# A change to a kernel

A Trainium2 kernel in Tile for eight cores. Each change is traced through the code before it is run; then its result is given, and at the end why.

## The inputs

From the reference program:

~~~python
kernel_name = 'mk_conv_preact_d2_conv_nchw256_r2_78ec61'
_drawn_inputs = setup_float32
def setup_float32(seed: int=0):
    np.random.seed(seed)
    _w = jnp.asarray
    def _rec_inputs():
        import jax
        import jax.numpy as jnp
        _gk = jax.random.key(0)
        x = -0.0003929 + 0.9999 * jax.random.normal(jax.random.fold_in(_gk, 1), (16, 128, 32, 32), jnp.float32)
        return x
    x = _rec_inputs()
    def _L0_conv_setup():
        import math
        import jax, jax.numpy as jnp
        from jax import lax
        import numpy as np
        DN = ('NCHW', 'OIHW', 'NCHW')
        key = jax.random.key(0)
        k0, k1, k2, k3, k4, k5 = jax.random.split(key, 6)
        n, c, h, w = (16, 128, 32, 32)
        x = jax.random.normal(k0, (n, c, h, w), jnp.float32)
        b1 = math.sqrt(3.0 / h)
        p1 = jax.random.uniform(k1, (h, c // 8), jnp.float32, -b1, b1)
        p3 = jax.random.normal(k2, (c, 1, 9, 9), jnp.float32) * 0.05
        p4 = jax.random.normal(k3, (c, 4, 5, 1), jnp.float32) * 0.05
        b5 = math.sqrt(3.0 / (c * w // 8))
        p5 = jax.random.uniform(k4, (c // 8, w, 1, 3 * c), jnp.float32, -b5, b5)
        p6 = jax.random.normal(k5, (c, 1, 1, 3), jnp.float32) * 0.3
        return {'x': x, 'p1': p1, 'p3': p3, 'p4': p4, 'p5': p5, 'p6': p6}
    _L0_conv_all = _L0_conv_setup()
    _L0_conv_in = {k: v for k, v in _L0_conv_all.items() if k in ('p1', 'p3', 'p4', 'p5', 'p6')}
    del _L0_conv_all
    def _L1_conv_setup():
        import jax, jax.numpy as jnp
        import numpy as np
        BN_EPS = 1e-05
        def _haar_details(x):
            B, C, H, W = x.shape
            xb = x.reshape(B, C, H // 2, 2, W // 2, 2)
            p = xb[:, :, :, 0, :, 0]
            q = xb[:, :, :, 0, :, 1]
            r = xb[:, :, :, 1, :, 0]
            s = xb[:, :, :, 1, :, 1]
            cH = (p + q - r - s) * 0.5
            cV = (p - q + r - s) * 0.5
            cD = (p - q - r + s) * 0.5
            return (cH, cV, cD)
        key = jax.random.key(0)
        k1, k2 = jax.random.split(key)
        B, C, H, W = (8, 128, 64, 64)
        x = jax.random.normal(k1, (B, C, H, W), dtype=jnp.float32)
        conv_w = jax.random.normal(k2, (C, 4 * C), dtype=jnp.float32) * (1.0 / np.sqrt(4 * C))
        gamma = jnp.ones((C,), dtype=jnp.float32)
        beta = jnp.zeros((C,), dtype=jnp.float32)
        return {'x': x, 'conv_w': conv_w, 'gamma': gamma, 'beta': beta}
    _L1_conv_all = _L1_conv_setup()
    _L1_conv_in = {k: v for k, v in _L1_conv_all.items() if k in ('conv_w', 'gamma', 'beta')}
    del _L1_conv_all
    return {'x': x, 'L0_conv_p1': _L0_conv_in['p1'], 'L0_conv_p3': _L0_conv_in['p3'], 'L0_conv_p4': _L0_conv_in['p4'], 'L0_conv_p5': _L0_conv_in['p5'], 'L0_conv_p6': _L0_conv_in['p6'], 'L1_conv_conv_w': _L1_conv_in['conv_w'], 'L1_conv_gamma': _L1_conv_in['gamma'], 'L1_conv_beta': _L1_conv_in['beta']}
def setup_float32(seed=0):
    import zlib
    import numpy as np
    out = dict(_drawn_inputs(seed))
    spreads = {'L1_conv_gamma': (1.0, 0.2), 'L1_conv_beta': (0.0, 0.1)}
    factors = {}
    for name, (base, spread) in spreads.items():
        noise = np.random.default_rng([zlib.crc32(name.encode()), seed]).standard_normal(out[name].shape)
        drawn = base * np.exp(spread * noise) if base else spread * noise
        out[name] = jnp.asarray(drawn.astype(out[name].dtype))
    for name, factor in factors.items():
        out[name] = (out[name] * factor).astype(out[name].dtype)
    return out
def setup_inputs():
    return {k: jnp.asarray(v).astype(jnp.bfloat16) for k, v in setup_float32(0).items()}
~~~

## The kernel

This version passes the check below.

~~~python
import numpy as np
import ml_dtypes
from concourse import mybir
import concourse.bass as bass
from concourse.libnrt import PhysicalAddress, get_dma_mask_from_physical, logical_to_physical_core_id
BF = mybir.dt.bfloat16
F32 = mybir.dt.float32
ALU = mybir.AluOpType
ACTF = mybir.ActivationFunctionType
G = [list(range(8))]
def input_shard_spec():
    s = ("core_a", "core_b", "hbm")
    return {
        "L0_conv_p3": (s, None, None, None),
        "L0_conv_p4": (s, None, None, None),
        "L0_conv_p6": (s, None, None, None),
    }
C_DM, C_GM, C_ID, C_B4, C_IP = 0, 8, 136, 264, 392
C_W = 520
Z_3, Z_4, Z_MK, Z_MC = 0, 128, 256, 264
Z_W = 266
def _consts():
    t = np.zeros((128, C_W), np.float32)
    q = np.arange(128)
    t[:, C_ID:C_ID + 128] = np.eye(128)
    t[:, C_B4:C_B4 + 128] = 0.25 * (q[:, None] // 4 == q[None, :] // 4)
    c_ = q % 32
    t[:, C_DM:C_DM + 8] = (c_[:, None] == np.arange(8)[None, :])
    t[:, C_GM:C_GM + 128] = -1.0 / 4096 * ((q[:, None] // 64 == c_[None, :] // 4) & (c_[None, :] < 8))
    t[:, C_IP:C_IP + 128] = np.eye(128).reshape(128, 8, 2, 8).transpose(0, 1, 3, 2).reshape(128, 128)
    z = np.zeros((128, Z_W), np.float32)
    z3 = z[:, Z_3:Z_3 + 128].reshape(128, 4, 2, 16)
    z4 = z[:, Z_4:Z_4 + 128].reshape(128, 4, 2, 16)
    for c in range(2):
        for e in range(16):
            eh, el = divmod(e, 4)
            for e1 in range(16):
                dy, dz = e1 - e + 4, e1 - e + 2
                if 0 <= dy < 9:
                    z3[32 * el + c * 9 + dy, eh, c, e1] = 1.0
                if 0 <= dz < 5:
                    z4[32 * el + c * 5 + dz, eh, c, e1] = 1.0
    mk = q[:, None] // 16 == np.arange(8)[None, :]
    mc = (q[:, None] // 16) % 2 == np.arange(2)[None, :]
    z = np.concatenate([z3.reshape(128, 128), z4.reshape(128, 128), mk, mc], axis=1)
    return t.astype(ml_dtypes.bfloat16), z.astype(ml_dtypes.bfloat16)
def kernel(tc, ins, outs):
    nc = tc.nc
    out = outs[0]
    x = ins["x"]
    p1, p3, p4, p5, p6 = (ins["L0_conv_" + k] for k in ("p1", "p3", "p4", "p5", "p6"))
    conv_w, gamma, beta = (ins["L1_conv_" + k] for k in ("conv_w", "gamma", "beta"))
    V, S, P, T = nc.vector, nc.scalar, nc.gpsimd, nc.tensor
    SP, ACT = mybir.EngineType.SP, mybir.EngineType.Activation
    pid = nc.sync.partition_id()
    _c, _z = _consts()
    ctab = nc.inline_tensor(_c, "ctab")
    ztab = nc.inline_tensor(_z, "ztab")
    ENG = mybir.EngineType
    with tc.sbuf_pool(name="sb", bufs=1) as sb, tc.psum_pool(name="ps", bufs=7) as ps, \
            tc.manual_schedule(engines={ENG.PE, ENG.Activation, ENG.DVE, ENG.Pool, ENG.SP}):
        def pst(name):
            return ps.tile([128, 512], F32, name=name, tag="ps")
        wz = sb.tile([128, 512], BF, name="wz")
        V.memset(wz[:], 0.0)
        pwm = ps.tile([128, 512], F32, name="pwm", tag="pwm", bufs=1)
        def warm_pe(n, w=512):
            for _ in range(n):
                T.matmul(pwm[:, 0:w], lhsT=wz[:, 0:128], rhs=wz[:, 0:w], start=True, stop=True)
        warm_pe(5)
        cst = sb.tile([128, C_W], BF, name="cst")
        zt = sb.tile([128, Z_W], BF, name="zt")
        p1b = sb.tile([128, 32], BF, name="p1b")
        p3d = sb.tile([128, 2, 4, 4, 15], BF, name="p3d")
        p4d = sb.tile([128, 4, 32], BF, name="p4d")
        p3r = sb.tile([18, 8, 9], BF, name="p3r")
        p4r = sb.tile([10, 32], BF, name="p4r")
        xa = sb.tile([128, 2, 17, 64], BF, name="xa")
        xb = sb.tile([128, 2, 1024], BF, name="xb")
        p5s = sb.tile([128, 4, 384], BF, name="p5s")
        p6b = sb.tile([128, 2, 3], BF, name="p6b")
        Wd = sb.tile([128, 512], BF, name="Wd")
        gb_ = sb.tile([128, 2], BF, name="gb_")
        V.memset(p4d[:], 0.0)
        V.memset(p3d[:], 0.0)
        nc.scalar.dma_start(out=p3r[:], in_=p3.rearrange("(b c) o dy dx -> (c o dy) b dx", c=2))
        nc.scalar.dma_start(out=zt[:], in_=ztab[:, :])
        nc.scalar.dma_start(out=p4r[:], in_=p4.rearrange("co (pr ci) dz o -> (ci dz o) (co pr)", ci=2))
        P.dma_start(out=p1b[:], in_=p1.rearrange("(hh hp) e -> hh (hp e)", hp=2).unsqueeze(0).broadcast_to([8, 16, 32]))
        for h in range(2):
            P.dma_start(out=p6b[:, h, :], in_=p6[8 * h:8 * h + 8].rearrange("c a b k -> c (a b k)").unsqueeze(0).broadcast_to([16, 8, 3]))
        def load_xa(h):
            src = x[:, bass.ds(pid * 16 + 8 * h, 8), :, :].rearrange("n c (hh hp) w -> (c hh) n (hp w)", hp=2)
            nc.sync.dma_start(out=xa[:, h, 0:16, :], in_=src)
        load_xa(0)
        nc.sync.dma_start(out=cst[:, 0:C_ID], in_=ctab[:, 0:C_ID])
        load_xa(1)
        p5v = p5.rearrange("e (jj w) o f -> jj w e (o f)", jj=4)
        for jj in range(4):
            nc.sync.dma_start(out=p5s[:, jj, :], in_=p5v[jj])
        nc.sync.dma_start(out=cst[:, C_ID:C_W], in_=ctab[:, C_ID:C_W])
        for i in range(2):
            nc.sync.dma_start(out=xb[:, i, :], in_=x[bass.ds(pid * 2 + i, 1), :, :, :].rearrange("n c h w -> c (n h w)"))
        nc.sync.dma_start(out=Wd[:], in_=conv_w[:, :])
        nc.sync.dma_start(out=gb_[:, 0:1], in_=gamma.rearrange("(c o) -> c o", o=1))
        nc.sync.dma_start(out=gb_[:, 1:2], in_=beta.rearrange("(c o) -> c o", o=1))
        ident = cst[:, C_ID:C_ID + 128]
        identp = cst[:, C_IP:C_IP + 128]
        eps = sb.tile([128, 1], F32, name="eps")
        V.memset(eps[:], 1e-5)
        V.memset(xa[:, :, 16, :], 1.0)
        ceps = sb.tile([128, 2], F32, name="ceps")
        V.memset(ceps[:, 0:1], 0.0)
        V.memset(ceps[:, 1:2], -1e-5)
        nhalf = sb.tile([128, 1], F32, name="nhalf")
        V.memset(nhalf[:], -0.5)
        warm = sb.tile([128, 1], F32, name="warm")
        S.activation(warm[:], eps[:], ACTF.Sqrt, bias=0.0, scale=1.0)
        t1s = sb.tile([128, 8, 17, 10], BF, name="t1s")
        P.memset(t1s[:, :, :, 0:10:9], 0.0)
        T4w = sb.tile([128, 32, 4, 16], BF, name="T4w")
        P.memset(T4w[:], 0.0)
        t4f = sb.tile([128, 2, 568], BF, name="t4f")
        P.memset(t4f[:, :, 544:568], 0.0)
        masks = sb.tile([128, 2], F32, name="masks")
        gb = sb.tile([128, 2, 34, 32], BF, name="gb")
        P.memset(gb[:, :, 0, :], 0.0)
        P.memset(gb[:, :, 33, :], 0.0)
        us = sb.tile([128, 2, 386], BF, name="us")
        P.memset(us[:, :, 0:386:385], 0.0)
        for q in range(4):
            V.tensor_copy(p3d[32 * q:32 * q + 18, :, q, :, 3:12], p3r[:].rearrange("k (h b) t -> k h b t", h=2))
        V.tensor_copy(masks[:], zt[:, Z_MC:Z_MC + 2])
        P1x = sb.tile([128, 2, 4, 2, 16], BF, name="P1x")
        def h_taps():
            V.tensor_tensor(P1x[:].rearrange("p h b c e -> p h (b c) e"),
                            p1b[:].rearrange("p (h e) -> p h e", h=2).unsqueeze(2).broadcast_to([128, 2, 8, 16]),
                            zt[:, Z_MK:Z_MK + 8].unsqueeze(1).unsqueeze(3).broadcast_to([128, 2, 8, 16]),
                            ALU.mult)
            for q in range(4):
                V.tensor_copy(p4d[32 * q:32 * q + 10, q, :], p4r[:])
        T3c = sb.tile([128, 96, 16], BF, name="T3c")
        T3w = sb.tile([128, 96, 2, 16], BF, name="T3w")
        def t3_taps(bh):
            for ea in range(2):
                pt = pst("pt3")
                for e_ in range(2):
                    eb = 2 * ea + e_
                    for p in range(4):
                        T.matmul(pt[32 * p:32 * p + 32, 192 * e_:192 * e_ + 192], lhsT=zt[:, Z_3 + 32 * eb:Z_3 + 32 * eb + 32],
                                 rhs=p3d[:, bh].rearrange("p q b t -> p (q b) t")[:, :, p:p + 12], start=True, stop=True,
                                 tile_position=(0, 32 * p))
                (V.tensor_copy if ea or bh else S.copy)(T3c[:, 48 * bh:48 * bh + 48, 8 * ea:8 * ea + 8],
                                                           pt[:, 0:384].rearrange("q (e t) -> q t e", e=8))
        def t3_masks(bh):
            for c in range(2):
                V.tensor_scalar(T3w[:, 48 * bh:48 * bh + 48, c, :], T3c[:, 48 * bh:48 * bh + 48, :], masks[:, c:1 + c], None, ALU.mult)
        T4c = sb.tile([128, 32, 16], BF, name="T4c")
        def t4_taps():
            pt4 = pst("pt4")
            for eb in range(4):
                for q in range(4):
                    T.matmul(pt4[32 * q:32 * q + 32, 128 * eb:128 * eb + 128], lhsT=zt[:, Z_4 + 32 * eb:Z_4 + 32 * eb + 32],
                             rhs=p4d[:].rearrange("p q o -> p (q o)"), start=True, stop=True, tile_position=(0, 32 * q))
            S.copy(T4c[:], pt4[:].rearrange("q (e o) -> q o e", e=16))
            for h in range(2):
                for q in range(4):
                    (P if h or q < 2 else V).tensor_copy(T4w[32 * q:32 * q + 32, 16 * h:16 * h + 16, 3 - q, :],
                                                         T4c[32 * q:32 * q + 32, 16 * h:16 * h + 16])
        h_taps()
        t3_taps(0)
        red = sb.tile([128, 2, 16], BF, name="red")
        B4 = sb.tile([128, 128], F32, name="B4")
        B4n = sb.tile([128, 128], F32, name="B4n")
        Mw = sb.tile([128, 2, 16, 8], BF, name="Mw")
        D = sb.tile([128, 2, 3, 128], BF, name="D")
        def stat_matrices():
            P.tensor_copy(B4[:], cst[:, C_B4:C_B4 + 128])
        def channel_sums(h):
            with nc.allow_low_precision("sums of 64, averaged over 64 rows"):
                V.tensor_reduce(red[:, h, :], xa[:, h, 0:16, :], axis=mybir.AxisListType.X, op=ALU.add)
        def mean_weights(h, m):
            V.tensor_tensor(Mw[:, h], m.unsqueeze(2).broadcast_to([128, 16, 8]),
                            cst[:, C_DM:C_DM + 8].unsqueeze(1).broadcast_to([128, 16, 8]), ALU.mult)
        def channel_means(h):
            pg = pst("pg")
            T.matmul(pg[:, 0:16], lhsT=cst[:, C_GM:C_GM + 128], rhs=red[:, h, :], start=True, stop=True)
            return pg
        p6f = sb.tile([128, 2, 3], F32, name="p6f")
        def diag(h):
            for tap in range(3):
                P.tensor_scalar(D[:, h, tap, :], identp, p6f[:, h, tap:tap + 1], None, ALU.mult)
        st6 = sb.tile([128, 2, 2, 6], F32, name="st6")
        mv = sb.tile([128, 2, 2], F32, name="mv")
        mi = sb.tile([128, 2, 2], F32, name="mi")
        ri = sb.tile([128, 2, 3], F32, name="ri")
        def stats_h(i, h):
            V.bn_stats(out=st6[:, i, h, :], in_=xb[:, i, 512 * h:512 * h + 512])
        def stats_a(i):
            V.bn_aggr(out=mv[:, i, :], in_=st6[:, i].rearrange("p h k -> p (h k)"))
        def stats_e2(i):
            V.scalar_tensor_tensor(mv[:, i, 1:2], mv[:, i, 0:1], mv[:, i, 0:1], mv[:, i, 1:2], ALU.mult, ALU.add)
        pbs = []
        def stats_b(i):
            pg = pwm if i else pst("pg")
            T.matmul(pg[:, 0:2], lhsT=B4[:], rhs=mv[:, i, :], start=True, stop=True)
            pbs.append(pg)
        def stats_v1(i):
            V.scalar_tensor_tensor(mi[:, i, :], pbs[i][:, 0:2], -1.0, ceps[:], ALU.mult, ALU.add)
        def stats_v2(i):
            V.scalar_tensor_tensor(ri[:, i, 0:1], pbs[i][:, 0:1], mi[:, i, 0:1], mi[:, i, 1:2], ALU.mult, ALU.subtract)
        def stats_c(i):
            S.activation(ri[:, i, 0:1], ri[:, i, 0:1], ACTF.Sqrt, bias=0.0, scale=1.0)
        def norm_r(i):
            V.reciprocal(ri[:, i, 1:2], ri[:, i, 0:1])
        def normalize(i, lo, hi):
            V.tensor_scalar(gb[:, i, 1 + lo:1 + hi, :].rearrange("p a b -> p (a b)"), xb[:, i, 32 * lo:32 * hi], mi[:, i, 0:1],
                            ri[:, i, 1:2], ALU.add, ALU.mult)
        def norm_s(i):
            V.tensor_scalar(ri[:, i, 2:3], ri[:, i, 1:2], 1.0 / float(np.sqrt(384.0)), None, ALU.mult)
        i75 = sb.tile([128, 128], BF, name="i75")
        i25 = sb.tile([128, 128], BF, name="i25")
        ihp = sb.tile([128, 128], BF, name="ihp")
        ihm = sb.tile([128, 128], BF, name="ihm")
        def scaled_identities(ts):
            for t_, v_ in ts:
                S.activation(t_[:], ident, ACTF.Copy, scale=v_)
        t3s = sb.tile([128, 8, 17, 8], BF, name="t3s")
        t4s = t4f[:, :, 0:544].rearrange("q h (j n c) -> q h j n c", j=4, c=8)
        uone = sb.tile([128, 2, 384], BF, name="uone")
        t6s = sb.tile([128, 8, 2, 8, 3, 2], BF, name="t6s")
        def stage1(h):
            for k2 in range(2):
                pt = pst("pt1")
                for k in range(2):
                    for hp in range(2):
                        for p in range(4):
                            T.matmul(pt[32 * p:32 * p + 32, 136 * k:136 * k + 136],
                                     lhsT=P1x[:, hp, 2 * k2 + k, :, :].rearrange("q c e -> q (c e)"),
                                     rhs=xa[:, h, :, hp * 32 + p:hp * 32 + 32:4], start=(hp == 0), stop=(hp == 1),
                                     tile_position=(0, 32 * p))
                pr = 4 * h + 2 * k2
                S.copy(t1s[:, pr:pr + 2, :, 1:9].rearrange("q b n j -> q (b n) j"),
                       pt[:, 0:272].rearrange("q (n j) -> q n j", j=8))
        def stage3(h):
            for k2 in range(2):
                pt = pst("pt3b")
                for k in range(2):
                    pair = 4 * h + 2 * k2 + k
                    for d in range(3):
                        T.matmul(pt[:, 136 * k:136 * k + 136],
                                 lhsT=T3w[:, 12 * pair + 4 * d:12 * pair + 4 * d + 4, :, :].rearrange("q t c e -> q (t c e)"),
                                 rhs=t1s[:, pair, :, d:d + 8], start=(d == 0), stop=(d == 2))
                pr = 4 * h + 2 * k2
                S.copy(t3s[:, pr:pr + 2].rearrange("q b n j -> q (b n j)"), pt[:, 0:272])
        def stage4(h):
            for k2 in range(2):
                pt = pst("pt4b")
                for k in range(4):
                    co = 8 * h + 4 * k2 + k
                    for pr in range(2):
                        for jp in range(2):
                            T.matmul(pt[64 * jp:64 * jp + 64, 68 * k:68 * k + 68],
                                     lhsT=T4w[:, 2 * co + pr, :, :].rearrange("q p e -> q (p e)"),
                                     rhs=t3s[:, 2 * (co // 4) + pr, :, jp:8:2].rearrange("q n j -> q j n"),
                                     start=(pr == 0), stop=(pr == 1), tile_position=(0, 64 * jp))
                S.copy(t4s[:, h, :, :, 4 * k2:4 * k2 + 4].rearrange("q j n c -> q (j n) c"),
                       pt[:, 0:272].rearrange("q (c n) -> q n c", c=4))
        def stage5_one(h):
            pu1 = pst("pu1")
            for jj in range(4):
                T.matmul(pu1[32 * jj:32 * jj + 32, 0:384], lhsT=t4f[:, h, 136 * jj + 128:136 * jj + 160], rhs=p5s[:, jj, :],
                         start=True, stop=True, tile_position=(0, 32 * jj))
            return pu1
        def one_evac(h, pu1):
            S.copy(uone[:, h], pu1[:, 0:384])
        pus = []
        def stage5(h, js=range(4)):
            if 0 in js:
                pus.append(pst("pu"))
            for jj in js:
                T.matmul(pus[h][:, 0:384], lhsT=t4s[:, h, jj, 0:16, :].rearrange("q n c -> q (n c)"),
                         rhs=p5s[:, jj, :], start=(jj == 0), stop=False)
        def shift(h):
            pu = pus[h]
            T.matmul(pu[:, 0:384], lhsT=Mw[:, h].rearrange("q n c -> q (n c)"), rhs=uone[:, h], start=False, stop=True)
        def shift_evac(h):
            S.copy(us[:, h, 1:385], pus[h][:, 0:384])
        pt6s = []
        def stage6(h):
            for k in range(3):
                pt = pst("pt6")
                for tap in range(3):
                    T.matmul(pt[:, 0:128], lhsT=us[:, h, k + tap:k + tap + 382:3], rhs=D[:, h, tap, :],
                             start=(tap == 0), stop=(tap == 2))
                pt6s.append(pt)
        def stage6_evac(h):
            for k in range(3):
                S.copy(t6s[:, :, h, :, k, :], pt6s[3 * h + k][:, 0:128].rearrange("p (s c i) -> p s c i", s=8, c=8))
        Wt = sb.tile([128, 5, 128], BF, name="Wt")
        pws = []
        def l1_weights():
            pw = pst("pw")
            T.matmul(pw[:, 0:128], lhsT=Wd[:, 0:128], rhs=ident, start=True, stop=True)
            pws.append(pw)
            pw = pst("pw")
            signs = [(1, 1, 1), (1, -1, -1), (-1, 1, -1), (-1, -1, 1)]
            for f in range(4):
                for j in range(3):
                    T.matmul(pw[:, 128 * f:128 * f + 128], lhsT=Wd[:, 128 * (j + 1):128 * (j + 2)],
                             rhs=(ihp if signs[f][j] > 0 else ihm)[:], start=(j == 0), stop=(j == 2))
            pws.append(pw)
        def l1_weights_evac():
            S.copy(Wt[:, 0, :], pws[0][:, 0:128])
            S.copy(Wt[:, 1:5, :].rearrange("p a b -> p (a b)"), pws[1][:])
        P.tensor_copy(p6f[:], p6b[:])
        t3_masks(0)
        t4_taps()
        warm_pe(1)
        stage1(0)
        stat_matrices()
        diag(0)
        diag(1)
        P.tensor_scalar(B4n[:], B4[:], 1.0 / 1024.0, None, ALU.mult)
        gf = sb.tile([128, 2], F32, name="gf")
        P.tensor_copy(gf[:], gb_[:])
        t3_taps(1)
        t3_masks(1)
        stage3(0)
        stage1(1)
        stage4(0)
        scaled_identities(((ihp, 0.5), (ihm, -0.5)))
        channel_sums(0)
        channel_sums(1)
        stage3(1)
        stage5(0, range(2))
        po0 = stage5_one(0)
        one_evac(0, po0)
        stage4(1)
        pm0 = channel_means(0)
        pm1 = channel_means(1)
        stage5(0, range(2, 4))
        stats_h(0, 0)
        mean_weights(0, pm0[:, 0:16])
        mean_weights(1, pm1[:, 0:16])
        stats_h(0, 1)
        po1 = stage5_one(1)
        one_evac(1, po1)
        stats_a(0)
        stage5(1, range(2))
        shift(0)
        shift_evac(0)
        stats_e2(0)
        stats_h(1, 0)
        stage5(1, range(2, 4))
        shift(1)
        shift_evac(1)
        stats_h(1, 1)
        stage6(0)
        stage6_evac(0)
        stage6(1)
        stage6_evac(1)
        stats_b(0)
        stats_a(1)
        stats_e2(1)
        stats_b(1)
        stats_v1(0)
        stats_v2(0)
        stats_c(0)
        l1_weights()
        stats_v1(1)
        norm_r(0)
        stats_v2(1)
        stats_c(1)
        normalize(0, 0, 17)
        norm_r(1)
        normalize(0, 17, 32)
        norm_s(0)
        normalize(1, 0, 17)
        normalize(1, 17, 32)
        norm_s(1)
        l1_weights_evac()
        scaled_identities(((i75, 0.75), (i25, 0.25)))
        pid_a = nc.scalar.partition_id()
        t6r = sb.tile([128, 8, 96], BF, name="t6r")
        with tc.collective(replica_groups=G, shared_outs=[t6r[:]], sems=1) as cc:
            (recv,) = cc.sems
            inc = cc.remote_dma_broadcast_einops(t6r[:], t6s[:].rearrange("p s h c k i -> p s (h c k i)"), remote_sem=recv,
                                                 rearrange="R p S f -> S p R f")
            cc.wait_inc(recv, inc, acquire=[t6r[:]])
        x1 = sb.tile([128, 2, 1024], BF, name="x1")
        sq = sb.tile([128, 2, 1024], BF, name="sq")
        sm = sb.tile([128, 2, 3, 2], F32, name="sm")
        Wr = sb.tile([128, 2, 5, 128], BF, name="Wr")
        nmb = sb.tile([128, 2], BF, name="nmb")
        def out0(i, r0, nr):
            pt = pst("po")
            for k in range(3):
                T.matmul(pt[:, 0:32 * nr], lhsT=t6r[:].rearrange("p r f -> p (r f)")[:, 2 * k + i:768:6],
                         rhs=gb[:, i, r0 + k:r0 + k + nr, :].rearrange("p a b -> p (a b)"),
                         start=(k == 0), stop=(k == 2))
            return pt
        def residual(i, j, r0, nr, pt):
            sl = slice(32 * r0, 32 * r0 + 32 * nr)
            V.scalar_tensor_tensor(x1[:, i, sl], pt[:, 0:32 * nr], ri[:, i, 2:3], xb[:, i, sl], ALU.mult, ALU.add,
                                   accum_out=sm[:, i, j, 0:1])
        def residual_sq(i, j, lo, hi):
            if i and j:
                V.scalar_tensor_tensor(sq[:, i, lo:hi], x1[:, i, lo:hi], 1.0, x1[:, i, lo:hi], ALU.mult, ALU.mult,
                                       accum_out=sm[:, i, j, 1:2])
            else:
                S.activation(sq[:, i, lo:hi], x1[:, i, lo:hi], ACTF.Square, accum_out=sm[:, i, j, 1:2])
        m2 = [sb.tile([128, 2], F32, name="m2%d" % i) for i in range(2)]
        nv = [sb.tile([128, 2], F32, name="nv%d" % i) for i in range(2)]
        pms = {}
        def gn2_sums():
            pm = pst("pm")
            for j in range(2):
                T.matmul(pm[:, 0:2], lhsT=B4n[:], rhs=sm[:, 0, j, :], start=(j == 0), stop=(j == 1))
            pms[0] = pm[:, 1:2]
            return pm
        def gn2_mean():
            pm = pst("pm")
            for j in range(3):
                T.matmul(pm[:, 0:1], lhsT=B4n[:], rhs=sm[:, 1, j, 0:1], start=(j == 0), stop=(j == 2))
            return pm
        def gn2_sq():
            pms[1] = pst("pq")[:, 0:1]
            for j in range(2):
                T.matmul(pms[1], lhsT=B4n[:], rhs=sm[:, 1, j, 1:2], start=(j == 0), stop=(j == 1))
        def gn2_m(i, pm):
            V.tensor_scalar(m2[i][:, 0:1], pm[:, 0:1], -1.0, None, ALU.mult)
            P.tensor_copy(nmb[:, i:i + 1], m2[i][:, 0:1])
        def gn2_m2(i, pm):
            V.scalar_tensor_tensor(m2[i][:, 1:2], pm[:, 0:1], m2[i][:, 0:1], eps[:], ALU.mult, ALU.add)
        def gn2_std(i):
            S.activation(nv[i][:, 0:1], pms[i], ACTF.Sqrt, bias=m2[i][:, 1:2], scale=1.0)
        def gn2_r(i):
            V.reciprocal(nv[i][:, 1:2], nv[i][:, 0:1])
        def gn2_c(i):
            V.tensor_scalar(Wr[:, i].rearrange("p a b -> p (a b)"), Wt[:].rearrange("p a b -> p (a b)"), nv[i][:, 1:2], None, ALU.mult)
        zq = sb.tile([128, 2, 16, 18], BF, name="zq")
        U = sb.tile([128, 2, 16, 32], BF, name="U")
        ys = {}
        bst = sb.tile([128, 15], F32, name="bst")
        P.memset(bst[:, 0:1], 1024.0)
        ua = sb.tile([128, 2], F32, name="ua")
        ssq = sb.tile([128, 2], F32, name="ssq")
        xs = sb.tile([128, 2, 2], BF, name="xs")
        sy = sb.tile([128, 6], F32, name="sy")
        P.memset(sy[:, 5:6], 2048e-5)
        pzs = {}
        zb = sb.tile([128, 2], F32, name="zb")
        def l1_zb(i):
            pc = pst("pc")
            T.matmul(pc[:, 0:1], lhsT=Wr[:, i, 0, :], rhs=nmb[:, i:i + 1], start=True, stop=True)
            S.copy(zb[:, i:i + 1], pc[:, 0:1])
        def l1_z(i):
            pz = pst("pz")
            gv = x1[:, i, :].rearrange("p (a ap b bp) -> p a ap b bp", a=16, ap=2, bp=2)
            for f in range(4):
                T.matmul(pz[:, 0:256], lhsT=Wr[:, i, 1 + f, :], rhs=gv[:, :, f // 2, :, f % 2], start=(f == 0), stop=(f == 3))
            pzs[i] = pz[:, 0:256].rearrange("p (a b) -> p a b", a=16)
        def l1_zq(i):
            S.activation(zq[:, i, :, 1:17], pzs[i], ACTF.Identity, scale=0.25, bias=zb[:, i:i + 1])
            if i == 0:
                S.activation(zq[:, i, :, 0:18:17], pzs[i][:, :, 0:16:15], ACTF.Identity, scale=0.25, bias=zb[:, i:i + 1])
        def l1_u(i):
            for b in range(2):
                if i == 0:
                    V.scalar_tensor_tensor(U[:, i, :, b:32:2], pzs[i], 0.75, zq[:, i, :, 2 * b:2 * b + 16], ALU.mult, ALU.add,
                                           accum_out=ua[:, b:b + 1])
                else:
                    V.scalar_tensor_tensor(U[:, i, :, 2 - b:32 - b:2], pzs[i][:, :, 1 - b:16 - b], 0.75,
                                           zq[:, i, :, 1 + b:16 + b], ALU.mult, ALU.add)
            if i:
                V.tensor_scalar(U[:, i, :, 0:32:31], pzs[i][:, :, 0:16:15], zb[:, i:i + 1], None, ALU.add)
        def l1_y0(i, hf):
            py = pst("py")
            ys[(i, hf)] = py
            T.matmul(py[:], lhsT=Wr[:, i, 0, :], rhs=x1[:, i, 512 * hf:512 * hf + 512], start=True, stop=False)
        def l1_bn(i, hf):
            if i:
                V.bn_stats(out=bst[:, 3 + 6 * hf:9 + 6 * hf], in_=ys[(i, hf)][:])
            else:
                S.activation(sq[:, i, 512 * hf:512 * hf + 512], ys[(i, hf)][:], ACTF.Square, accum_out=ssq[:, hf:hf + 1])
        def y_sum_a():
            P.tensor_copy(xs[:, 0, :], sm[:, 0, 0:2, 0])
            P.tensor_tensor(xs[:, 1, :], sm[:, 0, 0:2, 0], xs[:, 0, :], ALU.subtract)
            pss = pst("pss")
            for k in range(4):
                T.matmul(pss[:, 0:1], lhsT=Wr[:, 0, 0, :], rhs=xs[:, k // 2, k % 2:k % 2 + 1], start=(k == 0), stop=(k == 3))
            return pss
        def y_sum_b(pss):
            S.activation(sy[:, 0:1], pss[:, 0:1], ACTF.Copy, scale=1.0 / 1024.0)
            S.activation(sy[:, 1:2], ua[:, 0:1], ACTF.Identity, scale=2.0 / 1024.0, bias=sy[:, 0:1])
            S.activation(bst[:, 1:2], ua[:, 1:2], ACTF.Identity, scale=2.0 / 1024.0, bias=sy[:, 1:2])
        def y_sum_sq():
            S.activation(sy[:, 2:3], bst[:, 1:2], ACTF.Square, scale=32.0)
        def y_sum_neg():
            S.activation(sy[:, 3:4], sy[:, 2:3], ACTF.Identity, scale=-1.0, bias=sy[:, 5:6])
        def y_sum_c(h):
            S.activation(bst[:, 2:3] if h else sy[:, 4:5], ssq[:, h:h + 1], ACTF.Identity, scale=1.0, bias=sy[:, 3 + h:4 + h])
        V4 = sb.tile([128, 8, 2, 32], BF, name="V4")
        def l1_v():
            V.scalar_tensor_tensor(V4[:, :, 0, :], U[:, 1, 8:16, :], 3.0, U[:, 1, 7:15, :], ALU.mult, ALU.add)
            V.scalar_tensor_tensor(V4[:, 0:7, 1, :], U[:, 1, 8:15, :], 3.0, U[:, 1, 9:16, :], ALU.mult, ALU.add)
            V.tensor_scalar(V4[:, 7, 1, :], U[:, 1, 15, :], 4.0, None, ALU.mult)
        def l1_y(i, hf, parts=range(2)):
            py = ys[(i, hf)]
            if i and hf:
                T.matmul(py[:], lhsT=i25[:], rhs=V4[:].rearrange("p r a b -> p (r a b)"), start=False, stop=True)
                return
            pyv = py[:].rearrange("p (a r b) -> p r a b", r=2, b=32)
            c0 = 8 * hf
            if 0 in parts:
                for a in range(2):
                    T.matmul(pyv[:, a], lhsT=i75[:], rhs=U[:, i, c0:c0 + 8, :], start=False, stop=False)
            if 1 not in parts:
                return
            for a in ((0, 1) if hf else (1, 0)):
                lo, hi = max(c0 - 1 + 2 * a, 0), min(c0 + 7 + 2 * a, 16)
                d = lo - (c0 - 1 + 2 * a)
                T.matmul(pyv[:, a, d:d + hi - lo], lhsT=i25[:], rhs=U[:, i, lo:hi, :], start=False, stop=False)
                if hi - lo < 8:
                    e, s_ = (0, 0) if a == 0 else (7, 15)
                    T.matmul(pyv[:, a, e:e + 1], lhsT=i25[:], rhs=U[:, i, s_:s_ + 1, :], start=False, stop=True)
        pos = [out0(0, 0, 16), out0(0, 16, 16), out0(1, 0, 16), out0(1, 16, 8), out0(1, 24, 8)]
        residual(0, 0, 0, 16, pos[0])
        residual_sq(0, 0, 0, 512)
        residual(0, 1, 16, 16, pos[1])
        residual_sq(0, 1, 512, 1024)
        pm0 = gn2_sums()
        residual(1, 0, 0, 16, pos[2])
        residual(1, 1, 16, 8, pos[3])
        residual_sq(1, 0, 0, 768)
        residual(1, 2, 24, 8, pos[4])
        gn2_m(0, pm0)
        gn2_m2(0, pm0)
        residual_sq(1, 1, 768, 1024)
        gn2_std(0)
        warm_pe(1)
        pm1 = gn2_mean()
        warm_pe(1)
        gn2_sq()
        gn2_m(1, pm1)
        gn2_r(0)
        gn2_m2(1, pm1)
        gn2_c(0)
        gn2_std(1)
        warm_pe(1)
        l1_zb(0)
        l1_z(0)
        l1_zq(0)
        gn2_r(1)
        gn2_c(1)
        l1_y0(0, 0)
        l1_zb(1)
        l1_z(1)
        l1_u(0)
        l1_zq(1)
        l1_y0(0, 1)
        pss = y_sum_a()
        l1_y0(1, 0)
        l1_y0(1, 1)
        l1_u(1)
        l1_v()
        y_sum_b(pss)
        y_sum_sq()
        l1_y(0, 0)
        l1_bn(0, 0)
        y_sum_neg()
        y_sum_c(0)
        l1_y(0, 1, (0,))
        l1_y(1, 0)
        l1_bn(1, 0)
        l1_y(0, 1, (1,))
        l1_bn(0, 1)
        y_sum_c(1)
        l1_y(1, 1)
        l1_bn(1, 1)
        bsa = sb.tile([128, 8, 15], F32, name="bsa")
        with tc.collective(replica_groups=G, shared_outs=[bsa[:]], sems=1) as cc:
            (recv,) = cc.sems
            inc = cc.remote_dma_broadcast_einops(bsa[:], bst[:], remote_sem=recv,
                                                 repeat="R p f -> S p R f")
            cc.wait_inc(recv, inc, acquire=[bsa[:]])
        bmv = sb.tile([128, 2], F32, name="bmv")
        V.bn_aggr(out=bmv[:], in_=bsa[:].rearrange("p r k -> p (r k)"))
        ab = sb.tile([128, 2], F32, name="ab")
        rb = sb.tile([128, 2], F32, name="rb")
        S.activation(ab[:, 0:1], bmv[:, 1:2], ACTF.Sqrt, bias=0.0, scale=1.0)
        V.scalar_tensor_tensor(rb[:, 1:2], bmv[:, 0:1], -1.0, gf[:, 0:1], ALU.mult, ALU.mult)
        V.reciprocal(rb[:, 0:1], ab[:, 0:1])
        V.tensor_tensor(ab[:, 0:1], rb[:, 0:1], gf[:, 0:1], ALU.mult)
        V.scalar_tensor_tensor(ab[:, 1:2], rb[:, 1:2], rb[:, 0:1], gf[:, 1:2], ALU.mult, ALU.add)
        ry = sb.tile([128, 2048], BF, name="ry")
        fin = sb.tile([128, 2048], BF, name="fin")
        fins, bigs, cols = [], [], []
        x1f = x1[:].rearrange("p i f -> p (i f)")
        def yslice(o, w):
            return ys[(o // 1024, o // 512 % 2)][:, o % 512:o % 512 + w]
        def relu(o, w):
            S.activation(ry[:, o:o + w], yslice(o, w), ACTF.Relu, bias=ab[:, 1:2], scale=ab[:, 0:1])
        def add(o, w):
            V.tensor_tensor(fin[:, o:o + w], ry[:, o:o + w], x1f[:, o:o + w], ALU.add)
        def affine(o, w):
            V.tensor_scalar(ry[:, o:o + w], yslice(o, w), ab[:, 0:1], ab[:, 1:2], ALU.mult, ALU.add)
        relu(0, 256)
        affine(1536, 256)
        add(0, 256)
        relu(256, 256)
        affine(1792, 256)
        add(256, 256)
        relu(512, 512)
        V.scalar_tensor_tensor(fin[:, 1536:2048], ry[:, 1536:2048], 0.0, x1f[:, 1536:2048], ALU.max, ALU.add)
        add(512, 512)
        relu(1024, 512)
        add(1024, 512)
        o = 0
        for k, w in enumerate((256,) * 8):
            bigs.append(sb.tile([128, 7, w], BF, name="big%d" % k))
            fins.append(fin[:, o:o + w])
            cols.append((o // 1024, slice(o % 1024, o % 1024 + w)))
            o += w
        with tc.collective(replica_groups=G, shared_outs=[b_[:] for b_ in bigs], sems=len(bigs)) as cc:
            recvs = cc.sems
            for arm in tc.SwitchCoreId([mybir.EngineType.Pool], n=512):
                lg = arm.logical
                r = lg % 8
                dph = logical_to_physical_core_id(lg - r, arm.node_id_4, trn_type="TRN2")
                pa = PhysicalAddress.from_phys(dph)
                m = get_dma_mask_from_physical(arm.pa.phys, dph)
                if r == 0:
                    cc.wait_entry_barrier(synchronizes=[])
                for k in range(len(bigs)):
                    if r:
                        cc.remote_dma(bigs[k][:, r - 1], fins[k], remote_sem=recvs[k], pid=pa.pnc, routing_id=pa.rid,
                                      dma_engine_mask=m)
                    else:
                        cc.wait_inc(recvs[k], 80, acquire=[bigs[k][:]])
        ov = out.rearrange("(r i) c h w -> i c r (h w)", i=2)
        own = pid == 0
        own_a = pid_a == 0
        def store_own(lo, hi, act=False):
            i, o = divmod(lo, 1024)
            (nc.scalar if act else nc.sync).dma_start(out=ov[i][:, 0, o:o + hi - lo], in_=fin[:, lo:hi], cond=own_a if act else own)
        def store_others(k):
            i, sl = cols[k]
            nc.sync.dma_start(out=ov[i][:, 1:8, sl], in_=bigs[k][:], cond=own)
        store_own(0, 256)
        store_own(256, 512)
        store_own(1536, 2048)
        store_others(0)
        store_own(512, 1024, act=True)
        store_own(1024, 1536, act=True)
        store_others(1)
        for k in range(2, 8):
            store_others(k)
~~~

## The check

Each version is built for the chip and then run in the instruction-level simulator with its race detector on. The run must end, and the outputs must be finite and agree with the reference within bounds. A version can fail by a data race, a semaphore race, a deadlock, NaN or inf, wrong values, a read of memory that it has not written, or a refusal by the build. The simulator fills memory that was never written with NaN and refuses most reads of bytes that still belong to an earlier tile. Tile gives a tile its slot at its first write; tiles of one tag take their slots in the order in which the code first writes them, while other ready work may be reordered; a deadlock over slots is found when the kernel is built.

## Change 1, to the kernel above

~~~diff
--- before.py
+++ after.py
@@ -382,12 +382,12 @@
         l1_weights_evac()
         scaled_identities(((i75, 0.75), (i25, 0.25)))
         pid_a = nc.scalar.partition_id()
-        t6r = sb.tile([128, 8, 96], BF, name="t6r")
-        with tc.collective(replica_groups=G, shared_outs=[t6r[:]], sems=1) as cc:
-            (recv,) = cc.sems
-            inc = cc.remote_dma_broadcast_einops(t6r[:], t6s[:].rearrange("p s h c k i -> p s (h c k i)"), remote_sem=recv,
-                                                 rearrange="R p S f -> S p R f")
-            cc.wait_inc(recv, inc, acquire=[t6r[:]])
+        t6r = sb.tile([128, 2, 8, 48], BF, name="t6r")
+        with tc.collective(replica_groups=G, shared_outs=[t6r[:]], sems=2) as cc:
+            incs = [cc.remote_dma_broadcast_einops(t6r[:, h], t6s[:, :, h].rearrange("p s c k i -> p s (c k i)"),
+                                                   remote_sem=cc.sems[h], rearrange="R p S f -> S p R f") for h in range(2)]
+            for h in range(2):
+                cc.wait_inc(cc.sems[h], incs[h], acquire=[t6r[:, h]])
         x1 = sb.tile([128, 2, 1024], BF, name="x1")
         sq = sb.tile([128, 2, 1024], BF, name="sq")
         sm = sb.tile([128, 2, 3, 2], F32, name="sm")
@@ -396,7 +396,7 @@
         def out0(i, r0, nr):
             pt = pst("po")
             for k in range(3):
-                T.matmul(pt[:, 0:32 * nr], lhsT=t6r[:].rearrange("p r f -> p (r f)")[:, 2 * k + i:768:6],
+                T.matmul(pt[:, 0:32 * nr], lhsT=t6r[:].rearrange("p h r f -> p r h f")[:, :, :, 2 * k + i:48:6],
                          rhs=gb[:, i, r0 + k:r0 + k + nr, :].rearrange("p a b -> p (a b)"),
                          start=(k == 0), stop=(k == 2))
             return pt
~~~

### Trace

1. The diff, hunk by hunk.
 - `t6r` goes from `[128, 8, 96]` to `[128, 2, 8, 48]`. It stays bf16, in pool `sb`, bufs=1.
 - The first collective goes from `sems=1` to `sems=2`.
 - One broadcast of 96 columns per slot becomes two of 48. They read `t6s[:, :, h]`, write `t6r[:, h]` and use `cc.sems[h]`.
 - One `wait_inc` becomes two, with `acquire=[t6r[:, h]]`.
 - In `out0`, the stationary operand becomes `"p h r f -> p r h f"` with `[:, :, :, 2 * k + i:48:6]`. PSUM tags, `gb` and the matmul count are untouched.

2. Space. The old tile is 8*96*2 = 1536 bytes per partition, and the new one 2*8*48*2 = 1536. Nothing grows.

3. Source of each broadcast. `t6s` is `[128, 8, 2, 8, 3, 2]`, with steps s 96, h 48, c 6, k 2, i 1. `t6s[:, :, 0]` is `[128, 8, 8, 3, 2]`, and merging `c k i` gives `[128, 8, 48]` with steps 96 and 1. The merge is legal because 8*6 = 48 elements are dense. For h=1 the offset is 48, and slot 7 ends at 7*96 + 48 + 48 = 768, the row's end. The two halves cover all 768 elements once.

4. Who writes those bytes first? `stage6_evac(h)` runs `S.copy(t6s[:, :, h, :, k, :], ...)` for k = 0, 1, 2. Each writes 8*8*2 = 128 elements per partition, so three fill one half of 384. Both `stage6_evac(0)` and `stage6_evac(1)` precede the collective in the text. Each broadcast reads only its half, and the tracked write-to-read dependency covers it.

5. Destination. `t6r[:, h]` is `[128, 8, 48]` at element offset 384*h, dense. Under `"R p S f -> S p R f"`, sender R's slot S lands on core S at index R: eight runs of 48 elements per partition per half. The halves are [0, 384) and [384, 768), so nothing written by one broadcast overlaps the other. Every run lies inside the row, and only later dimensions step within a partition, as the Trainium skill's DMA rules require. A run is 96 bytes where it was 192. Both are below the 512 bytes that the DMA page gives for line rate.

6. Is a slice of a shared output accepted as a remote target? The last collective declares `shared_outs=[b_[:] for b_ in bigs]` and targets `bigs[k][:, r - 1]`, also a slice. For a target, the form is already in use. `acquire` on a slice is new: elsewhere it names a whole `t6r[:]`, `bsa[:]` or `bigs[k][:]`. The helper's body is not printed, so no rule on it can be read. The two slices together name exactly the declared tile.

7. Semaphores. Trip h=0 sends on `cc.sems[0]` and returns `incs[0]`; trip h=1 sends on `cc.sems[1]` and returns `incs[1]`. Then come wait 0 on sems[0] for incs[0] and wait 1 on sems[1] for incs[1]. Could increments of broadcast 1 satisfy wait 0? The Trainium skill's DMA page warns that two transfers in flight on one semaphore can pass a wait early; here each transfer has its own, which removes that case. `sems=len(bigs)` asks for eight later, so two is no unusual count.

8. Deadlock? Every core runs the same code: both sends are issued before either wait. No core's second send sits behind a wait for a peer's data, so no cycle forms even if half 1 arrives first. Reader `out0` comes after both waits in the text. The collective is still one block with one entry.

9. Do the readers wait for both halves? The stationary read for every k and i spans h = 0 and 1, so it overlaps the regions acquired by both `wait_inc` calls. Half 0's acquisition alone cannot release it. No local instruction wrote `t6r` earlier, and its bytes belong to a bufs=1 tile of their own name, so an early peer write clobbers nothing of an older tile.

10. Index mapping in `out0`. The old slice `2k+i:768:6` yields 128 columns: number m reads 6m + 2k + i. With m = 16r + 8h + c this is 96r + 48h + 6c + 2k + i. The new shape is `[128, 8, 2, 8]`: slice 2k+i:48:6 has 8 entries for starts 0 to 5 (start 5 ends at 47). Steps are r 48, h 384, c 6, iterated r, h, c.
 - First, m=0, k=0, i=0: offset 0, sender 0, h 0, c 0. Old offset 0 is the same value.
 - Middle, m=57 = 16*3+8+1, k=1, i=1: new 144 + 384 + 6 + 3 = 537, which is half 1, r 3, f 9. Old 342 + 3 = 345 = 3*96 + 48 + 9. Same datum.
 - Last, m=127, k=2, i=1: new 336 + 384 + 42 + 5 = 767; old 762 + 5 = 767. Same datum.
 Output channel order is unchanged, so `ri` and `xb` still match.

11. Is the new stationary operand legal? It is bf16 in SBUF, starts at partition 0, has 128 partitions and 128 columns, and has three element steps within the partition: 48, 384, 6. The Trainium skill's SBUF page describes an operand as one start plus step/count pairs in a 4-D layout, with dim 0 alone giving partitions. Three in-partition pairs fit, and no step nears the 16-bit limit. The dimensions cannot be merged: 2 steps of 384 do not nest under 48.

12. Does fast weight load object? It applies for 128 non-fp32 columns and splits them into four chunks of 32. Its quoted column step limit, up to 1024 elements, is met by step 6. Here a 32-column chunk is two senders, and chunks start 96 elements apart rather than 192. How the code generator treats a three-step pattern is not stated in the Trainium skill. Every printed `lhsT` elsewhere has a single free step, while `rhs` operands such as `t1s[:, pair, :, d:d + 8]` carry two. This stays an open risk with no printed line making it a refusal.

13. Neighbours. The extra DMA and wait sit between `scaled_identities` and `out0`, which already had to wait there. The PSUM ring is unaffected, since no `pst` call is added or moved.

14. Weighing. Bytes, ordering, semaphores and column order all close. The riskiest new access is the three-step `lhsT` read of `t6r`. Its values are closed by the equality 96r + 48h + 6c in step 10, and its order by the two `cc.wait_inc(cc.sems[h], incs[h], acquire=[t6r[:, h]])`. What remains is a possible builder refusal of that operand or of the partial acquire, on unseen lines. The forecast is a pass.

Verdict before the run: it passes the check (chance of passing: 76 in 100).

### Result

The version was refused by the build.

~~~text
AssertionError: matmul: the stationary operand (lhsT) lowers to [[768, 128], [48, 8], [384, 2], [6, 8]], which must be a [K, M] pattern with exactly one free dimension (got 4 dims including the partition dim); slice or rearrange lhsT so its free dims merge (the compiler back end: "RHS AP can only have one free dimension")
~~~

## Trying a fix

The message refuses the stationary operand of the matmul in `out0`. Its first pair, [768, 128], is the partitions; [48, 8], [384, 2] and [6, 8] are sender, half and channel. Only one free dimension is allowed. The change set this off by moving the half outside the sender in `t6r`: 8 channels at step 6 span 48, but the next half lies 384 away, so nothing merges. In the old row 8*6 = 48 and 2*48 = 96 nest, giving 128 columns at step 6. Step 11 took three free steps as legal. The repair must supply that row order again without rejoining the broadcasts. Swapping the order of the columns instead would permute the output partitions against `xb` and `ri`. A local copy per half leaves both dense remote targets untouched. The kernel's other `lhsT` reads were already accepted in the passing version.

~~~diff
--- before.py
+++ after.py
@@ -389,4 +389,7 @@
             for h in range(2):
                 cc.wait_inc(cc.sems[h], incs[h], acquire=[t6r[:, h]])
+        t6m = sb.tile([128, 8, 96], BF, name="t6m")
+        for h in range(2):
+            V.tensor_copy(t6m[:, :, 48 * h:48 * h + 48], t6r[:, h])
         x1 = sb.tile([128, 2, 1024], BF, name="x1")
         sq = sb.tile([128, 2, 1024], BF, name="sq")
@@ -397,5 +400,5 @@
             pt = pst("po")
             for k in range(3):
-                T.matmul(pt[:, 0:32 * nr], lhsT=t6r[:].rearrange("p h r f -> p r h f")[:, :, :, 2 * k + i:48:6],
+                T.matmul(pt[:, 0:32 * nr], lhsT=t6m[:].rearrange("p r f -> p (r f)")[:, 2 * k + i:768:6],
                          rhs=gb[:, i, r0 + k:r0 + k + nr, :].rearrange("p a b -> p (a b)"),
                          start=(k == 0), stop=(k == 2))
~~~

Each copy moves 8*48 bf16 elements and waits for its own half's count; together they fill all 768 columns. The matmul then reads one free step of 6 with 128 entries, the form that passed before. The new tile costs 1536 bytes per partition, and the vector queue gains two instructions before `residual`, which needed this data anyway. What remains is a fault in the two-semaphore collective or its partial acquires that the refusal hid; a pass is likelier. Chance of passing: 86 in 100.

The patched version passed the check.

The run confirms that the operand is accepted and that two broadcasts with partial acquires pass; it was not run on a chip. The patch cures the fault: `out0` now reads a row it may read. It gives up the direct read of `t6r`, for two vector copies and a second tile of 1536 bytes per partition. Targeting column slices of a `[128, 8, 96]` tile is another place to mend.

## Why change 1 failed

The rule comes from the message: the `lhsT` of a matmul must be [K, M] with exactly one free dimension. Free dimensions merge only where each outer step equals the inner step times the inner count. Before the change, the sender-outermost rows of `t6r`, flattened with `"p r f -> p (r f)"`, kept the slice to one step. The copies into `t6m` restore that order.

On a chip. The build refuses this version, so no program exists and nothing reaches a chip.

The trace in hindsight. Step 11 went wrong. It asked whether the operand was legal and closed on "Three in-partition pairs fit", using the general 4-D layout on the SBUF page as if it also governed TensorE's stationary operand. That page gives what an operand can encode; the rule on the stationary operand is narrower and comes from the message.

Step 11 also computed the deciding fact, that the dimensions cannot merge, and drew nothing from it. Step 12 had the printed evidence: it noted that every other `lhsT` has a single free step while `rhs` operands carry two, then left this as an open risk. The passing code takes pains over it: `t1s`, used as `rhs`, keeps separate dimensions, while `T3w`, `T4w`, `Mw` and `t4s` are each grouped into one before serving as `lhsT`.

Step 8's conclusion holds, but it does not need both sends to come before either wait. By default `cc.wait_inc` holds no engine; it makes this core's later reads and writes of the acquired buffers wait. The partial acquires that steps 6 and 14 left open passed in the patched version.

The index mapping of step 10 holds. Step 14 named the right access and the right possible refusal, but forecast a pass.

To carry over. When a change alters the layout of a tile that a matmul reads as `lhsT`, write the step and count of each free dimension after slicing and check that each outer step equals inner step times inner count, so that all merge into one. Two free steps in a moving operand of the same kernel are no evidence for the stationary one.
